# A change to a kernel

A Trainium2 kernel in raw Bass. Each change is traced through the code before it is run; then its result is given, and at the end why.

## The inputs

From the reference program:

~~~python
kernel_name = 'mk_adj_preln_d4_adj_r2_fb45a6'
~~~

The reference program's inputs, by name, type and shape:

~~~text
x: float32 [8, 1024, 128]
adj: int32 [8, 1024, 1024]
L0_gnn_W: float32 [256, 128]
L0_gnn_b: float32 [128]
L1_gnn_W_msg: float32 [128, 128]
L1_gnn_W_upd: float32 [128, 128]
L1_gnn_bias: float32 [128]
L2_gnn_W: float32 [128, 128]
L2_gnn_a: float32 [1, 256]
L3_gnn_W: float32 [128, 128]
L3_gnn_a: float32 [1, 256]
~~~

## The kernel

This version passes the check below. Parts that the changes do not touch are left out, as marked.

~~~python
from contextlib import ExitStack
import numpy as np
import concourse.bass as bass
from concourse import mybir
DT = mybir.dt
ALU = mybir.AluOpType
ACT = mybir.ActivationFunctionType
AX = mybir.AxisListType
B, N, C = 8, 1024, 128
# ... lines 10 to 22 stand in the diff
    x_v = x.rearrange("b (t p) c -> b p t c", p=P)
    out_v = out.rearrange("b (t p) c -> b p t c", p=P)
    adj_v = adj.rearrange("b (t p) m -> b p t m", p=P)
    table = [nc.dram_tensor(f"h0_table{i}", [ROWS, C], f32, kind="Internal").ap() for i in range(2)]
    ctx = ExitStack()
    with ctx:
        def sb(name, shape, dt=f32):
            return ctx.enter_context(nc.sbuf_tensor(name, shape, dt))
        def ps(name, shape, dt=f32):
            return ctx.enter_context(nc.psum_tensor(name, shape, dt))
# ... lines 33 to 46 stand in the diff
        zrow = sb("zrow", [1, C])
        w0_s = sb("w0_s", [P, 2, C])
        w1m_s, w1u_s, w2_s, w3_s = (sb(n, [P, C]) for n in ("w1m_s", "w1u_s", "w2_s", "w3_s"))
        w2t, w3t = sb("w2t", [P, C]), sb("w3t", [P, C])
# ... lines 51 to 83 stand in the diff
        split3 = sb("split3", [P, T, 3], bf16)
# ... lines 85 to 93 stand in the diff
        rsum = sb("rsum", [P, T])
        mean_s = sb("mean_s", [P, C])
        ps_d = ps("ps_d", [P, N])
        ps_z = ps("ps_z", [P, 2, HALF])
        ps_t = [ps(f"ps_t{i}", [P, N], f16) for i in range(2)]
        ps_zb = ps_z[0:6, 1, :].bitcast(bf16)
        s_w = sem("s_w")
        s_iota = sem("s_iota")
# ... lines 102 to 104 left out
        s_wsd = sem("s_wsd")
        s_wsc = sem("s_wsc")
# ... lines 107 to 113 stand in the diff
        s_idx = sem("s_idx")
        s_rows = [sem(f"s_rows{i}") for i in range(2)]
        s_pool = sem("s_pool")
# ... lines 117 to 126 left out
        s_hi, s_rest, s_mid, s_lo = sem("s_hi"), sem("s_rest"), sem("s_mid"), sem("s_lo")
# ... lines 128 to 134 stand in the diff
        s_sp = sem("s_sp")
# ... lines 136 to 139 left out
        s_peak = sem("s_peak")
        s_z = sem("s_z")
# ... lines 142 to 150 left out
        s_chain = sem("s_chain")
        block = ctx.enter_context(nc.Block())
        def over_graphs(eng, lead0, body, last):
            lead0()
            body(0, 0, None)
            with eng.Fori(0, (B - 2) // 2) as k:
                body(2 * k + 1, 1, 2 * k)
                body(2 * k + 2, 0, 2 * k + 1)
            body(B - 1, 1, B - 2)
            last()
        @block.sync
        def _(sp):
            for dst, src in ((w0_s[:, :, :], w0.rearrange("(k p) c -> p k c", p=P)), (w1m_s[:, :], w1m),
                             (w1u_s[:, :], w1u), (w2_s[:, :], w2), (w3_s[:, :], w3)):
                sp.dma_start(dst, src).then_inc(s_w, 16)
            for dst, src in ((a2_s, a2), (a3_s, a3)):
                sp.dma_start(dst[:, :], src.rearrange("a (k c) -> (a c) k", k=2), allow_slow_non_contiguous=True).then_inc(s_w, 16)
# ... lines 168 to 184 stand in the diff
            def lead0():
# ... lines 186 to 243 stand in the diff
            A_.activation(w2t[:, :], ps_d[:, 0:P], ACT.Copy).then_inc(s_wc, 1)
            A_.activation(w3t[:, :], ps_d[:, P:2 * P], ACT.Copy).then_inc(s_wc, 1)
# ... lines 246 to 261 stand in the diff
                act.wait_ge(s_pv, 2 * d + layer - 1)
                A_.activation(vmat[:, :, 0:C], ps_d[:, :].rearrange("p (t c) -> p t c", t=T), ACT.Copy)\
                  .then_inc(s_vm, 1)
            def exps(d, layer, half, m):
                one = layer == 2
# ... lines 267 to 270 left out
                slot = u % 2
                k1, k2 = (-1.0, -SLOPE) if one else (1.0, 1.0)
                act.wait_ge(s_z, zbase + (u + 1 if one else 2 * u + 1))
                A_.activation(e_s[half][:, m, :], ps_z[:, slot if one else 0, :], ACT.Exp, scale=k1,
                              bias=bias1[:, m:m + 1]).then_inc(s_e, 1)
                if not one:
# ... lines 277 to 283 stand in the diff
                    q = half * (T // 2) + n
# ... lines 285 to 327 stand in the diff
            def mark(ins):
                ins.then_inc(s_chain, 1)
                done[0] += 1
            def step(ins):
                mark(ins)
                dve.wait_ge(s_chain, done[0])
            def clear():
# ... lines 335 to 348 stand in the diff
            mark(V.tensor_scalar(mask_neg[:, :], ident[:, :], -MASK_GAIN, None, ALU.mult))
# ... lines 350 to 355 stand in the diff
            def norm(src, dst):
                for t in range(T):
                    mark(V.bn_stats(st[:, t, :], src[:, t, :]))
                dve.wait_ge(s_chain, done[0])
                for t in range(T):
                    mark(V.bn_aggr(mv[:, t, :], st[:, t, :]))
                dve.wait_ge(s_chain, done[0])
                step(V.tensor_scalar(var[:, :], mv[:, :, 1], EPS, None, ALU.add))
                step(V.tensor_scalar(y0[:, :].bitcast(i32), var[:, :].bitcast(i32), -0.5, 1597463007.0, ALU.mult, ALU.add))
                for _ in range(3):
                    step(V.scalar_tensor_tensor(t0[:, :], y0[:, :], -0.5, y0[:, :], ALU.mult, ALU.mult))
                    step(V.tensor_tensor(t0[:, :], t0[:, :], var[:, :], ALU.mult))
                    step(V.scalar_tensor_tensor(y0[:, :], t0[:, :], 1.5, y0[:, :], ALU.add, ALU.mult))
                for t in range(T - 1):
                    mark(V.tensor_scalar(dst[:, t, :], src[:, t, :], mv[:, t, 0:1], y0[:, t:t + 1],
                                         ALU.subtract, ALU.mult))
                t = T - 1
                return V.tensor_scalar(dst[:, t, :], src[:, t, :], mv[:, t, 0:1], y0[:, t:t + 1],
# ... lines 374 to 393 stand in the diff
                dve.wait_ge(s_pt, d + 1)
                V.tensor_copy(pool_t[:, :], ps_z[:, :, :]).then_inc(s_poolt, 1)
# ... lines 396 to 399 left out
                mark(V.scalar_tensor_tensor(x_s[:, :, :], upd[:, :, :], 0.0, x_s[:, :, :], ALU.max, ALU.add))
                dve.wait_ge(s_chain, done[0])
# ... lines 402 to 408 stand in the diff
                dve.wait_ge(s_mid, d + 1)
                V.tensor_tensor(lo[:, :, :], rest[:, :, :], mid[:, :, :], ALU.subtract).then_inc(s_lo, 1)
                dve.wait_ge(s_up, d + 1)
# ... lines 412 to 418 stand in the diff
                for t in range(T):
                    mark(V.scalar_tensor_tensor(upd[:, t, :], ps_z[:, t // 4, (t % 4) * C:(t % 4 + 1) * C],
                                                rdeg[:, t:t + 1], upd[:, t, :], ALU.mult, ALU.add))
                dve.wait_ge(s_chain, done[0])
                step(V.scalar_tensor_tensor(x_s[:, :, :], upd[:, :, :], 0.0, x_s[:, :, :], ALU.max, ALU.add))
            def parts(col, dst, at):
                step(V.tensor_copy(dst[:, :, at], col))
                step(V.tensor_tensor(left[:, :], col, dst[:, :, at], ALU.subtract))
                step(V.tensor_copy(dst[:, :, at + 1], left[:, :]))
                return V.tensor_tensor(dst[:, :, at + 2], left[:, :], dst[:, :, at + 1], ALU.subtract)
# ... lines 429 to 440 stand in the diff
                    step(V.tensor_scalar(left[:, :], att[:, :, C], 0.0, None, ALU.is_equal))
                    step(V.tensor_tensor(rsum[:, :], att[:, :, C], left[:, :], ALU.add))
# ... lines 443 to 452 left out
            def layer2_end(d):
                attended(d, 2)
                V.tensor_scalar(upd[:, :, :], att[:, :, 0:C], 0.0, None, ALU.min).then_inc(s_neg, 1)
# ... lines 456 to 472 stand in the diff
                step(V.tensor_scalar(zmax[:, :], wmax[:, :], -1.0, least[:, 0:1], ALU.add, ALU.add))
                step(V.tensor_tensor(zmax[:, :], zmax[:, :], sd[:, :, 0], ALU.add))
                step(V.scalar_tensor_tensor(peak[:, :], zmax[:, :], SLOPE, zmax[:, :], ALU.mult, ALU.max))
                mark(V.tensor_tensor(ucol[:, :], sd[:, :, 0], peak[:, :], ALU.subtract))
                V.scalar_tensor_tensor(vcol[:, :], sd[:, :, 0], SLOPE, peak[:, :], ALU.mult, ALU.subtract).then_inc(s_peak, 1)
                dve.wait_ge(s_peak, d + 1)
                dve.wait_ge(s_chain, done[0])
                step(parts(ucol[:, :], split6, 0))
                parts(vcol[:, :], split6, 3).then_inc(s_sp, 1)
            def layer3_end(d):
# ... lines 483 to 485 left out
                for t in range(T):
                    i = V.scalar_tensor_tensor(x_s[:, t, :], mean_s[:, :], empty[:, t:t + 1], x_s[:, t, :],
                                               ALU.mult, ALU.add)
                    if t < T - 1:
                        mark(i)
                    else:
# ... lines 492 to 555 stand in the diff
        def _(pe):
            mm = nc.tensor.matmul
            pe.wait_ge(s_w, 16 * 9)
            pe.wait_ge(s_const, 1)
            nc.tensor.transpose(ps_d[:, 0:P], w2_s[:, :], ident[:, :]).then_inc(s_wt, 1)
            nc.tensor.transpose(ps_d[:, P:2 * P], w3_s[:, :], ident[:, :]).then_inc(s_wt, 1)
            pe.wait_ge(s_wc, 2)
            mm(ps_d[:, 0:2], w2t[:, :], a2_s[:, :], start=True, stop=True).then_inc(s_wsd, 1)
            mm(ps_d[:, 2:4], w3_s[:, :], a3_s[:, :], start=True, stop=True).then_inc(s_wsd, 1)
            pe.wait_ge(s_wsc, 2)
            def transposes(src, dst):
                for t in range(T):
                    last = nc.tensor.transpose(dst(t), src[:, t, :], ident[:, :])
                return last
            def to_d(t):
# ... lines 571 to 580 stand in the diff
                for t in range(T):
# ... lines 582 to 595 stand in the diff
                pe.wait_ge(s_htc, 3 * d + layer)
            def project(dst, w):
# ... lines 598 to 612 stand in the diff
                h_transposes(d, layer)
                for t in range(T):
                    mm(ps_z[:, 0, 2 * t:2 * t + 2], h_t[:, t * P:(t + 1) * P], wsd, start=True, stop=True)
                project(to_d, w).then_inc(s_pv, 1)
            def part_rows(value, split, n):
                pe.wait_ge(s_sp, value)
                for t in range(T):
# ... lines 620 to 629 stand in the diff
                    pe.wait_ge(s_em, 32 * d + (layer - 2) * 16 + (half + 1) * T)
                o = 16 * d + (layer - 2) * 8 + q
                if q >= 2:
                    pe.wait_ge(s_oc, o - 1)
                for m in range(T):
# ... lines 635 to 669 stand in the diff
                    sums(d, 3, 1, n)
                pe.wait_ge(s_oc, 16 * d + 15)
# ... lines 672 to 687 stand in the diff
    import concourse.bacc as bacc
# ... lines 689 to 699 left out
~~~

## The check

Each version is built for the chip and then run in the instruction-level simulator with its race detector on. The run must end, and the outputs must be finite and agree with the reference within bounds. A version can fail by a data race, a semaphore race, a deadlock, NaN or inf, wrong values, a read of memory that it has not written, or a refusal by the build. The simulator fills memory that was never written with NaN and refuses most reads of bytes that still belong to an earlier tile.

## Change 1, to the kernel above

~~~diff
--- before.py
+++ after.py
@@ -10,13 +10,19 @@
 P = 128
 T = N // P
 S = 25
-ROUNDS = (S + 7) // 8
+SLOTS = S
+ROUNDS = (SLOTS + 7) // 8
+K8 = 8 * ROUNDS
+MEM = 4
+Q = N // MEM
+PAT = 2 ** MEM
+CODE = 128
 HALF = N // 2
 SLOPE = 0.2
 EPS = 1e-5
 FP8_BIG = 2.0 ** 15
 MASK_GAIN = 2.0 ** 85
-ROWS = N + 1
+ROWS = Q * PAT + 1
 def build(nc, x, adj, w0, b0, w1m, w1u, b1, w2, a2, w3, a3, out):
     f32, f16, bf16, i32, u32, fp8 = DT.float32, DT.float16, DT.bfloat16, DT.int32, DT.uint32, DT.float8e5
     V, A_, G = nc.vector, nc.scalar, nc.gpsimd
@@ -33,14 +39,20 @@
         def sem(name):
             return ctx.enter_context(nc.semaphore(name))
         part_i = sb("part_i", [P, P], i32)
-        col_i = sb("col_i", [P, N], i32)
+        group_i = sb("group_i", [P, Q], i32)
+        member_i = sb("member_i", [P, 32], i32)
         part = sb("part", [P, P])
         ident = sb("ident", [P, P])
         ident16 = sb("ident16", [P, P], f16)
         mask_pos = sb("mask_pos", [P, P], bf16)
         mask_neg = sb("mask_neg", [P, P], bf16)
         identb = sb("identb", [P, P], bf16)
-        desc = sb("desc", [P, N], f16)
+        group = sb("group", [P, Q], f16)
+        member = sb("member", [P, 32])
+        weigh = sb("weigh", [P, 32], f16)
+        weigh_f = sb("weigh_f", [P, 32])
+        first_row = sb("first_row", [P, P], f16)
+        keep = sb("keep", [P, T, K8])
         sel_a = sb("sel_a", [P, P], bf16)
         sel_b = sb("sel_b", [P, P], bf16)
         inv_n = sb("inv_n", [P, P])
@@ -51,33 +63,47 @@
         a2_s, a3_s = sb("a2_s", [P, 2]), sb("a3_s", [P, 2])
         w2sd, w3sd = sb("w2sd", [P, 2]), sb("w3sd", [P, 2])
         b0_s, b1_s = sb("b0_s", [P, C]), sb("b1_s", [P, C])
-        adj_s = [sb(f"adj_s{i}", [P, T, N], f16) for i in range(2)]
-        mask = sb("mask", [P, T, N], fp8)
+        adj_s = sb("adj_s", [P, T, N], f16)
+        adj_l = sb("adj_l", [P, 4, N], f16)
+        adj_t = [sb(f"adj_t{i}", [P, T, N], f16) for i in range(2)]
+        mask = [sb(f"mask{i}", [P, T, N], fp8) for i in range(2)]
         x_lead = sb("x_lead", [P, T, C])
         x_s = sb("x_s", [P, T, C])
-        h0 = [sb(f"h0_{i}", [P, T, C]) for i in range(2)]
-        vals = sb("vals", [P, N], f16)
-        top = sb("top", [P, 8 * ROUNDS], f16)
-        idx = [sb(f"idx{i}", [P, 8 * ROUNDS], u32) for i in range(2)]
-        rows = [sb(f"rows{i}", [P, S, C]) for i in range(2)]
+        h0 = sb("h0", [P, T, C])
+        subsets = [sb(f"subsets{g}", [P, PAT, C]) for g in range(2)]
+        code_s = [sb(f"code_s{i}", [P, Q]) for i in range(2)]
+        code = sb("code", [P, Q])
+        top = sb("top", [P, T, K8])
+        topi = sb("topi", [P, T, K8], i32)
+        cum = sb("cum", [P, T, K8])
+        idx = [sb(f"idx{i}", [P, T, K8], u32) for i in range(2)]
+        rows = [sb(f"rows{i}", [P, SLOTS, C]) for i in range(2)]
         pool = sb("pool", [P, T, C])
-        pool_t = sb("pool_t", [P, N])
         h = sb("h", [P, T, C])
         h_t = sb("h_t", [P, N])
-        upd = sb("upd", [P, T, C])
-        hi, mid, lo = (sb(n, [P, T, C], bf16) for n in ("hi", "mid", "lo"))
-        rest = sb("rest", [P, T, C])
         vmat = sb("vmat", [P, T, C + 1])
         att = sb("att", [P, T, C + 1])
         e_s = [sb(f"e_s{i}", [P, T, HALF]) for i in range(2)]
-        e_two = [sb(f"e_two{i}", [P, HALF]) for i in range(2)]
-        rel = sb("rel", [P, N])
+        e_two = sb("e_two", [P, 2, HALF])
+        rel = e_two[:, :, :].rearrange("p a n -> p (a n)")
+        def in_e(i, k, dt=f32):
+            flat = e_s[i][:, :, :].rearrange("p t n -> p (t n)").bitcast(dt)
+            return flat[:, k * N:(k + 1) * N].rearrange("p (t c) -> p t c", t=T)
+        h0_d = in_e(0, 0)
+        pool_t = in_e(0, 1).rearrange("p t c -> p (t c)")
+        upd = in_e(1, 0)
+        rest = in_e(1, 1)
+        hi, mid, lo = (in_e(1, k, bf16) for k in (4, 5, 6))
+        def in_h(k):
+            flat = h[:, :, :].rearrange("p t c -> p (t c)").bitcast(i32)
+            return flat[:, k * T * K8:(k + 1) * T * K8].rearrange("p (t k) -> p t k", t=T)
+        subset, count, over, less = (in_h(k) for k in range(4))
         st = sb("st", [P, T, 6])
         mv = sb("mv", [P, T, 2])
         y0 = sb("y0", [P, T])
         t0 = sb("t0", [P, T])
         var = sb("var", [P, T])
-        degsum = sb("degsum", [P, T])
+        degsum = [sb(f"degsum{i}", [P, T]) for i in range(2)]
         rdeg = sb("rdeg", [P, T])
         sd = sb("sd", [P, T, 2])
         bias1, bias2 = sb("bias1", [P, T]), sb("bias2", [P, T])
@@ -85,9 +111,7 @@
         split6 = sb("split6", [P, T, 6], bf16)
         left = sb("left", [P, T])
         left2 = sb("left2", [P, T])
-        row_s = sb("row_s", [P, N], bf16)
-        row_r = sb("row_r", [P, N], bf16)
-        row_uv = sb("row_uv", [P, N], bf16)
+        row = sb("row", [P, N], bf16)
         least = sb("least", [P, 1])
         wmax, zmax, peak, ucol, vcol, empty = (sb(n, [P, T]) for n in
                                                ("wmax", "zmax", "peak", "ucol", "vcol", "empty"))
@@ -107,7 +131,14 @@
         s_zero = sem("s_zero")
         s_xl = sem("s_xl")
         s_xs = sem("s_xs")
-        s_adj = [sem(f"s_adj{i}") for i in range(2)]
+        s_adj = sem("s_adj")
+        s_lead = [sem(f"s_lead{i}") for i in range(2)]
+        s_lt = sem("s_lt")
+        s_at = sem("s_at")
+        s_code = sem("s_code")
+        s_codes = sem("s_codes")
+        s_coded = sem("s_coded")
+        s_h0d = sem("s_h0d")
         s_gate = sem("s_gate")
         s_h0 = sem("s_h0")
         s_tab = sem("s_tab")
@@ -128,7 +159,6 @@
         s_upd = sem("s_upd")
         s_msg = sem("s_msg")
         s_x1 = sem("s_x1")
-        s_tr = sem("s_tr")
         s_mask = sem("s_mask")
         s_pv = sem("s_pv")
         s_vm = sem("s_vm")
@@ -168,17 +198,20 @@
             for dst, src in ((b0_s, b0), (b1_s, b1)):
                 sp.dma_start(dst[:, :], src.rearrange("(a c) -> a c", a=1).broadcast_to([P, C])).then_inc(s_w, 16)
             def lead(b):
-                sp.wait_ge(s_h0, b)
-                sp.dma_start(x_lead[:, :, :], x_v[b]).then_inc(s_xl, 16)
+                sp.wait_ge(s_h0, 2 * b)
+                sp.dma_start(x_lead[:, :, :], x[b].rearrange("(p t) c -> p t c", t=T)).then_inc(s_xl, 16)
             def put_table(b, par):
-                sp.wait_ge(s_h0, b + 1)
-                sp.sem_inc(s_gate, 1)
-                if not (isinstance(b, int) and b < 2):
-                    sp.wait_ge(s_pool, T * (b - 1))
-                sp.dma_start(table[par][0:N, :].rearrange("(t p) c -> p t c", p=P), h0[par][:, :, :]).then_inc(s_tab, 16)
-            def dense_in(d):
+                for g in range(2):
+                    sp.wait_ge(s_h0, 2 * b + g + 1)
+                    sp.dma_start(table[par][0:Q * PAT, :].rearrange("(p g r) c -> g p (r c)", g=2, r=PAT)[g],
+                                 subsets[g][:, :, :]).then_inc(s_tab, 16)
+            def dense_in(d, par):
                 sp.wait_ge(s_out, 16 * d + 16)
                 sp.dma_start(x_s[:, :, :], x_v[d]).then_inc(s_xs, 16)
+                sp.wait_ge(s_tab, 32 * d + 32)
+                single = table[par][0:Q * PAT, :].rearrange("(t a r) c -> r a t c", a=P // MEM, r=PAT)
+                for m in range(MEM):
+                    sp.dma_start(h0_d[m:P:MEM], single[PAT // 2 >> m]).then_inc(s_h0d, 16)
             def dense_out(d):
                 sp.wait_ge(s_y, d + 1)
                 sp.dma_start(out_v[d], x_s[:, :, :]).then_inc(s_out, 16)
@@ -186,58 +219,75 @@
                 sp.sem_inc(s_out, 16)
                 sp.wait_ge(s_const, 1)
                 for i in range(2):
-                    sp.dma_start(table[i][N:ROWS, :], zrow[:, :]).then_inc(s_zero, 16)
+                    sp.dma_start(table[i][Q * PAT:ROWS, :], zrow[:, :]).then_inc(s_zero, 16)
                 lead(0)
                 put_table(0, 0)
             def body(b, par, d):
                 if d is not None:
-                    dense_in(d)
+                    dense_in(d, 1 - par)
                 if not (isinstance(b, int) and b == B - 1):
                     lead(b + 1)
                     put_table(b + 1, 1 - par)
                 if d is not None:
                     dense_out(d)
             def last():
-                dense_in(B - 1)
+                dense_in(B - 1, 1)
                 dense_out(B - 1)
             over_graphs(sp, lead0, body, last)
             sp.wait_ge(s_out, 16 * B + 16)
         @block.gpsimd
         def _(gp):
             G.iota(part_i[:, :], [[0, P]], base=0, channel_multiplier=1).then_inc(s_iota, 1)
-            G.iota(col_i[:, :], [[-1, N]], base=N, channel_multiplier=0).then_inc(s_iota, 1)
+            G.iota(group_i[:, :], [[-CODE, Q]], base=CODE * Q, channel_multiplier=0).then_inc(s_iota, 1)
+            G.iota(member_i[:, :], [[-MEM, 32]], base=0, channel_multiplier=1).then_inc(s_iota, 1)
             G.memset(ident[:, :], 0.0).then_inc(s_iota, 1)
-            gp.wait_ge(s_iota, 3)
+            gp.wait_ge(s_iota, 4)
             G.affine_select(out=ident[:, :], in_=ident[:, :], compare_op=ALU.not_equal, fill=1.0, base=0,
                             pattern=[[-1, P]], channel_multiplier=1).then_inc(s_iota, 1)
             def gate():
                 gp.sem_inc(s_gate, 1)
-            def load_adj(b, par):
-                gp.dma_start(adj_s[par][:, :, :], adj_v[b]).then_inc(s_adj[par], 16)
-            def gather(b, b_par, t):
+            def load_pair(b, i):
+                gp.dma_start(adj_l[:, i % 2 * 2:i % 2 * 2 + 2, :], adj_v[b][:, 2 * i:2 * i + 2, :])\
+                  .then_inc(s_lead[i % 2], 16)
+            def gather(b, par, t):
                 slot = t % 2
-                gp.wait_ge(s_idx, T * b + t + 1)
                 if not (isinstance(b, int) and T * b + t < 2):
                     gp.wait_ge(s_pool, T * b + t - 1)
+                    gate()
+                for r in range(SLOTS):
+                    gp.indirect_dma_start(rows[slot][:, r, :], None, table[par],
+                                          bass.IndirectOffsetOnAxis(ap=idx[par][:, t, r:r + 1], axis=0))\
+                      .then_inc(s_rows[slot], 16)
+            def pairs(b, i):
+                if not (isinstance(b, int) and b == 0 and i < 2):
+                    gp.wait_ge(s_lt, T * b + 2 * i - 2)
+                    gate()
+                load_pair(b, i)
+            def body(b, par, d):
+                more = not (isinstance(b, int) and b == B - 1)
+                if d is not None:
+                    gp.wait_ge(s_peak, d)
+                    gate()
+                    gp.dma_start(adj_s[:, :, :], adj_v[d]).then_inc(s_adj, 16)
+                if more:
+                    pairs(b + 1, 0)
+                    pairs(b + 1, 1)
+                gp.wait_ge(s_tab, 32 * b + 32)
                 gate()
-                for r in range(S):
-                    gp.indirect_dma_start(rows[slot][:, r, :], None, table[b_par],
-                                          bass.IndirectOffsetOnAxis(ap=idx[slot][:, r:r + 1], axis=0))\
-                      .then_inc(s_rows[slot], 16)
-            def body(b, par, d):
-                gp.wait_ge(s_tab, 16 * b + 16)
+                gp.wait_ge(s_idx, b + 1)
                 gate()
                 for t in range(T):
                     gather(b, par, t)
-                    if t == T - 2 and not (isinstance(b, int) and b == B - 1):
-                        if d is not None:
-                            gp.wait_ge(s_peak, d + 1)
-                            gate()
-                        load_adj(b + 1, 1 - par)
+                    if more and t in (1, 2):
+                        pairs(b + 1, t + 1)
             def lead0():
-                load_adj(0, 0)
                 gp.wait_ge(s_zero, 32)
-            over_graphs(gp, lead0, body, lambda: None)
+                for i in range(4):
+                    pairs(0, i)
+            def last():
+                gp.wait_ge(s_peak, B - 1)
+                gp.dma_start(adj_s[:, :, :], adj_v[B - 1]).then_inc(s_adj, 16)
+            over_graphs(gp, lead0, body, last)
         @block.scalar
         def _(act):
             act.wait_ge(s_wt, 2)
@@ -246,16 +296,28 @@
             act.wait_ge(s_wsd, 2)
             A_.activation(w2sd[:, :], ps_d[:, 0:2], ACT.Copy).then_inc(s_wsc, 1)
             A_.activation(w3sd[:, :], ps_d[:, 2:4], ACT.Copy).then_inc(s_wsc, 1)
-            def masks(d):
+            def lead_tile(b, par, k):
+                if k < T:
+                    act.wait_ge(s_lt, T * b + k + 1)
+                    A_.activation(adj_t[par][:, :, k * P:(k + 1) * P],
+                                  ps_t[k % 2][:, :].rearrange("p (j n) -> p j n", j=T), ACT.Copy).then_inc(s_at, 1)
+                if k > 0:
+                    act.wait_ge(s_code, T * b + k)
+                    if k > 2:
+                        act.sem_inc(s_gate, 1)
+                        act.wait_ge(s_coded, T * b + k - 2)
+                    A_.activation(code_s[(k - 1) % 2][:, :], ps_t[(k - 1) % 2][:, :].bitcast(f32)[:, Q:2 * Q],
+                                  ACT.Copy).then_inc(s_codes, 1)
+            def masks(b, par):
+                act.wait_ge(s_at, T * b + T)
+                act.sem_inc(s_gate, 1)
                 for m in range(T):
-                    act.wait_ge(s_tr, T * d + m + 1)
-                    act.sem_inc(s_gate, 1)
-                    A_.activation(mask[:, m, :], ps_t[m % 2][:, :], ACT.Copy, scale=FP8_BIG, bias=-FP8_BIG, saturate=False,
-                                  accum_out=degsum[:, m:m + 1]).then_inc(s_mask, 1)
+                    A_.activation(mask[par][:, m, :], adj_t[par][:, m, :], ACT.Copy, scale=FP8_BIG, bias=-FP8_BIG,
+                                  saturate=False, accum_out=degsum[par][:, m:m + 1]).then_inc(s_mask, 1)
             def relu_t(d, layer):
                 act.wait_ge(s_ht, 3 * d + layer)
                 A_.activation(h_t[:, :], ps_d[:, :], ACT.Relu).then_inc(s_htc, 1)
-            def rows_of(n, value, row, count):
+            def rows_of(n, value):
                 act.wait_ge(s_spt, value)
                 A_.activation(row[0:n, :], ps_zb[0:n, :], ACT.Copy).then_inc(s_row, 1)
             def vmats(d, layer):
@@ -277,7 +339,7 @@
                     act.wait_ge(s_z, zbase + 2 * u + 2)
                 if u >= 2:
                     act.wait_ge(s_em, tile - 1)
-                A_.activation(e_two[slot][:, :], ps_z[:, slot if one else 1, :], ACT.Exp, scale=k2,
+                A_.activation(e_two[:, slot, :], ps_z[:, slot if one else 1, :], ACT.Exp, scale=k2,
                               bias=bias2[:, m:m + 1]).then_inc(s_e, 1)
             def sums(d, layer, half):
                 for n in range(T // 2):
@@ -285,43 +347,58 @@
                     act.wait_ge(s_o, 16 * d + (layer - 2) * 8 + q + 1)
                     A_.activation(att[:, q, :], ps_d[:, (q % 2) * HALF:(q % 2) * HALF + C + 1], ACT.Copy)\
                       .then_inc(s_oc, 1)
-            def attention(d, layer):
+            def attention(d, layer, b, par):
                 for m in range(T):
                     exps(d, layer, 0, m)
+                    if m in (1, 5) and b is not None and (layer == 2 or m < 6):
+                        lead_tile(b, par, (2 if layer == 2 else 6) + m // 4)
                 for m in range(T):
                     exps(d, layer, 1, m)
+                    if b is not None and (m == 1 or m == 5 and layer == 2):
+                        lead_tile(b, par, (4 if layer == 2 else 8) + m // 4)
                     if m % 2 == 1:
                         n = m // 2
                         act.wait_ge(s_o, 16 * d + (layer - 2) * 8 + n + 1)
                         A_.activation(att[:, n, :], ps_d[:, (n % 2) * HALF:(n % 2) * HALF + C + 1], ACT.Copy)\
                           .then_inc(s_oc, 1)
                 sums(d, layer, 1)
-            def dense(d):
+            def dense(d, b, par):
                 act.wait_ge(s_pt, d + 1)
                 A_.activation(h_t[:, :], ps_d[:, :], ACT.Copy).then_inc(s_h0t, 1)
-                masks(d)
+                if b is not None:
+                    lead_tile(b, par, 0)
                 relu_t(d, 1)
                 act.wait_ge(s_hm, d + 1)
                 A_.activation(hi[:, :, :], ps_z[:, :, :], ACT.Copy).then_inc(s_hi, 1)
                 act.wait_ge(s_rest, d + 1)
                 A_.activation(mid[:, :, :], rest[:, :, :], ACT.Copy).then_inc(s_mid, 1)
+                if b is not None:
+                    lead_tile(b, par, 1)
                 relu_t(d, 2)
                 vmats(d, 2)
-                rows_of(3, 3 * d + 1, row_s, 3)
-                attention(d, 2)
+                rows_of(3, 3 * d + 1)
+                attention(d, 2, b, par)
                 act.wait_ge(s_neg, d + 1)
                 A_.activation(upd[:, :, :], upd[:, :, :], ACT.Exp).then_inc(s_exp, 1)
                 relu_t(d, 3)
                 vmats(d, 3)
-                rows_of(3, 3 * d + 2, row_r, 3)
-                rows_of(6, 3 * d + 3, row_uv, 6)
-                attention(d, 3)
+                rows_of(3, 3 * d + 2)
+                rows_of(6, 3 * d + 3)
+                attention(d, 3, b, par)
                 act.wait_ge(s_mean, d + 1)
                 A_.activation(mean_s[:, :], ps_d[:, 0:C], ACT.Copy).then_inc(s_meanc, 1)
             def body(b, par, d):
+                masks(b, par)
+                more = not (isinstance(b, int) and b == B - 1)
                 if d is not None:
-                    dense(d)
-            over_graphs(act, lambda: None, body, lambda: dense(B - 1))
+                    dense(d, b + 1 if more else None, 1 - par)
+                else:
+                    for k in range(T + 1):
+                        lead_tile(b + 1, 1 - par, k)
+            def lead0():
+                for k in range(T + 1):
+                    lead_tile(0, 0, k)
+            over_graphs(act, lead0, body, lambda: dense(B - 1, None, None))
         @block.vector
         def _(dve):
             done = [0]
@@ -335,14 +412,18 @@
                 dve.wait_ge(s_chain, done[0])
                 dve.sem_clear(s_chain)
                 done[0] = 0
-            dve.wait_ge(s_iota, 4)
+            dve.wait_ge(s_iota, 5)
             mark(V.memset(zrow[:, :], 0.0))
             mark(V.memset(inv_n[:, :], 1.0 / N))
             mark(V.memset(vmat[:, :, C:C + 1], 1.0))
-            for row in (row_s, row_r, row_uv):
-                mark(V.memset(row[:, :], 0.0))
+            mark(V.memset(row[:, :], 0.0))
             mark(V.tensor_copy(part[:, :], part_i[:, :]))
-            mark(V.tensor_copy(desc[:, :], col_i[:, :]))
+            mark(V.tensor_copy(group[:, :], group_i[:, :]))
+            mark(V.tensor_copy(member[:, :], member_i[:, :]))
+            mark(V.memset(keep[:, :, 0:1], 0.0))
+            mark(V.memset(keep[:, :, 1:K8], 1.0))
+            for g in range(2):
+                mark(V.memset(subsets[g][:, 0, :], 0.0))
             mark(V.tensor_copy(ident16[:, :], ident[:, :]))
             mark(V.tensor_copy(identb[:, :], ident[:, :]))
             mark(V.tensor_scalar(mask_pos[:, :], ident[:, :], MASK_GAIN, None, ALU.mult))
@@ -350,6 +431,12 @@
             dve.wait_ge(s_chain, done[0])
             mark(V.tensor_scalar(sel_a[:, :], part[:, :], 3.0, None, ALU.is_lt))
             step(V.tensor_scalar(sel_b[:, :], part[:, :], 3.0, None, ALU.is_ge))
+            mark(V.tensor_scalar(first_row[:, :], part[:, :], 1.0, None, ALU.is_lt))
+            step(V.tensor_scalar(weigh_f[:, :], member[:, :], 0.0, 24.0, ALU.is_equal, ALU.mult))
+            for m in range(1, MEM):
+                step(V.tensor_scalar(weigh[:, :], member[:, :], float(m), 16.0 + (PAT // 2 >> m), ALU.is_equal, ALU.mult))
+                step(V.tensor_tensor(weigh_f[:, :], weigh_f[:, :], weigh[:, :], ALU.add))
+            step(V.tensor_copy(weigh[:, :], weigh_f[:, :]))
             step(V.scalar_tensor_tensor(sel_b[:, :], part[:, :], 6.0, sel_b[:, :], ALU.is_lt, ALU.mult))
             V.memset(left[:, :], 0.0).then_inc(s_const, 1)
             dve.wait_ge(s_w, 16 * 9)
@@ -374,20 +461,45 @@
                                        ALU.subtract, ALU.mult)
             def lead(b, par):
                 dve.wait_ge(s_xl, 16 * b + 16)
-                step(norm(x_lead, h0[par]))
-                V.tensor_scalar(h0[par][:, :, :], h0[par][:, :, :], 0.0, None, ALU.max).then_inc(s_h0, 1)
-            def indices(b, par, t):
-                if t == 0:
-                    dve.wait_ge(s_adj[par], (b // 2 + 1) * 16 if isinstance(b, int) else (b - par) * 8 + 16)
-                dve.wait_ge(s_rows[t % 2], 16 * S * (T // 2 * b + t // 2))
-                step(V.tensor_tensor(vals[:, :], adj_s[par][:, t, :], desc[:, :], ALU.mult))
+                step(norm(x_lead, h0))
+                if not (isinstance(b, int) and b == 0):
+                    dve.wait_ge(s_tab, 32 * b)
+                for g in range(2):
+                    sub = subsets[g]
+                    for m in range(MEM):
+                        mark(V.tensor_scalar(sub[:, PAT // 2 >> m, :], h0[:, MEM * g + m, :], 0.0, None, ALU.max))
+                    dve.wait_ge(s_chain, done[0])
+                    step(V.tensor_tensor(sub[:, 3, :], sub[:, 1, :], sub[:, 2, :], ALU.max))
+                    step(V.tensor_tensor(sub[:, 5:8, :], sub[:, 1:4, :], sub[:, 4:5, :].broadcast_to([P, 3, C]), ALU.max))
+                    V.tensor_tensor(sub[:, 9:16, :], sub[:, 1:8, :], sub[:, 8:9, :].broadcast_to([P, 7, C]), ALU.max)\
+                     .then_inc(s_h0, 1)
+            def tops(b, t):
+                dve.wait_ge(s_codes, T * b + t + 1)
+                V.scalar_tensor_tensor(code[:, :], ps_t[t % 2][:, :].bitcast(f32)[:, 0:Q], 0.0, code_s[t % 2][:, :],
+                                       ALU.is_gt, ALU.mult).then_inc(s_coded, 1)
+                dve.wait_ge(s_coded, T * b + t + 1)
+                dve.sem_inc(s_gate, 1)
                 for r in range(ROUNDS):
-                    step(V.max(top[:, 8 * r:8 * r + 8], vals[:, :]))
+                    step(V.max(top[:, t, 8 * r:8 * r + 8], code[:, :]))
                     if r < ROUNDS - 1:
-                        step(V.match_replace(vals[:, :], top[:, 8 * r:8 * r + 8], vals[:, :], 0.0))
-                V.tensor_scalar(idx[t % 2][:, :], top[:, :], -1.0, float(N), ALU.mult, ALU.add).then_inc(s_idx, 1)
+                        step(V.match_replace(code[:, :], top[:, t, 8 * r:8 * r + 8], code[:, :], 0.0))
+            def indices(b, par):
+                step(V.tensor_copy(topi[:, :, :], top[:, :, :]))
+                mark(V.tensor_scalar(subset[:, :, :], topi[:, :, :], PAT - 1, None, ALU.bitwise_and))
+                step(V.tensor_scalar(count[:, :, :], topi[:, :, :], 4, 7, ALU.arith_shift_right, ALU.bitwise_and))
+                mark(V.tensor_scalar(topi[:, :, :], topi[:, :, :], 3, 0xFFF0, ALU.arith_shift_right, ALU.bitwise_and))
+                step(V.tensor_tensor_scan(cum[:, :, :].rearrange("p t k -> p (t k)"), keep[:, :, :].rearrange("p t k -> p (t k)"),
+                                          count[:, :, :].rearrange("p t k -> p (t k)"), 0.0, ALU.mult, ALU.add))
+                for i in range(1, MEM + 1):
+                    step(V.tensor_scalar(over[:, :, :], cum[:, :, :], float(S + i), None, ALU.is_ge))
+                    step(V.tensor_tensor(less[:, :, :], subset[:, :, :], over[:, :, :], ALU.subtract))
+                    step(V.tensor_tensor(subset[:, :, :], subset[:, :, :], less[:, :, :], ALU.bitwise_and))
+                step(V.tensor_scalar(topi[:, :, :], topi[:, :, :], -1.0, float(Q * PAT), ALU.mult, ALU.add))
+                if not (isinstance(b, int) and b < 2):
+                    dve.wait_ge(s_pool, T * (b - 1))
+                V.tensor_tensor(idx[par][:, :, :], topi[:, :, :], subset[:, :, :], ALU.add).then_inc(s_idx, 1)
             def pooled(b, t):
-                dve.wait_ge(s_rows[t % 2], 16 * S * (T // 2 * b + t // 2 + 1))
+                dve.wait_ge(s_rows[t % 2], 16 * SLOTS * (T // 2 * b + t // 2 + 1))
                 V.tensor_reduce(pool[:, t, :], rows[t % 2][:, :, :].rearrange("p r c -> p c r"), AX.X, ALU.max)\
                  .then_inc(s_pool, 1)
             def layer0(d):
@@ -402,7 +514,7 @@
             def normed(d, layer):
                 norm(x_s, h).then_inc(s_h, 1)
                 dve.wait_ge(s_chain, done[0])
-            def layer1(d):
+            def layer1(d, par):
                 dve.wait_ge(s_hi, d + 1)
                 V.tensor_tensor(rest[:, :, :], ps_z[:, :, :].rearrange("p a (t c) -> p (a t) c", t=T // 2), hi[:, :, :],
                                 ALU.subtract).then_inc(s_rest, 1)
@@ -412,7 +524,7 @@
                 step(V.tensor_tensor(upd[:, :, :], ps_d[:, :].rearrange("p (t c) -> p t c", t=T),
                                      b1_s[:, None, :].broadcast_to([P, T, C]), ALU.add))
                 dve.wait_ge(s_mask, T * d + T)
-                step(V.tensor_scalar(rdeg[:, :], degsum[:, :], 1.0 / FP8_BIG, float(N), ALU.mult, ALU.add))
+                step(V.tensor_scalar(rdeg[:, :], degsum[par][:, :], 1.0 / FP8_BIG, float(N), ALU.mult, ALU.add))
                 step(V.tensor_scalar(rdeg[:, :], rdeg[:, :], 1.0, None, ALU.max))
                 step(V.reciprocal(rdeg[:, :], rdeg[:, :]))
                 dve.wait_ge(s_msg, d + 1)
@@ -429,12 +541,14 @@
             def logits(d, layer):
                 dve.wait_ge(s_pv, 2 * d + layer - 1)
                 step(V.tensor_copy(sd[:, :, :], ps_z[:, 0, 0:2 * T].rearrange("p (t k) -> p t k", k=2)))
-            def combine(d, layer):
+            def combine(d, layer, b):
                 for u in range(2 * T):
                     half, m = u // T, u % T
                     dve.wait_ge(s_e, 64 * d + (layer - 2) * 32 + 2 * u + 2)
-                    V.tensor_tensor(e_s[half][:, m, :], e_s[half][:, m, :], e_two[u % 2][:, :],
+                    V.tensor_tensor(e_s[half][:, m, :], e_s[half][:, m, :], e_two[:, u % 2, :],
                                     ALU.min if layer == 2 else ALU.max).then_inc(s_em, 1)
+                    if b is not None and u % 4 == 1 and (layer == 2 or u < 12):
+                        tops(b, (1 if layer == 2 else 5) + u // 4)
             def attended(d, layer):
                 dve.wait_ge(s_oc, 16 * d + (layer - 1) * 8)
                 if layer == 2:
@@ -456,17 +570,18 @@
                 dve.wait_ge(s_exp, d + 1)
                 step(V.scalar_tensor_tensor(upd[:, :, :], att[:, :, 0:C], 0.0, upd[:, :, :], ALU.max, ALU.add))
                 step(V.scalar_tensor_tensor(x_s[:, :, :], upd[:, :, :], -1.0, x_s[:, :, :], ALU.add, ALU.add))
-            def layer3_peaks(d, par):
+            def layer3_peaks(d):
                 logits(d, 3)
                 mark(V.tensor_copy(bias1[:, :], sd[:, :, 1]))
                 mark(V.tensor_scalar(bias2[:, :], sd[:, :, 1], SLOPE, None, ALU.mult))
                 parts(sd[:, :, 1], split3, 0).then_inc(s_sp, 1)
                 dve.wait_ge(s_rb, d + 1)
                 step(V.tensor_reduce(least[:, :], ps_d[:, :], AX.X, ALU.min))
-                step(V.tensor_scalar(rel[:, :], ps_d[:, :], least[:, 0:1], 1.0, ALU.subtract, ALU.add))
-                for t in range(T):
-                    mark(V.tensor_tensor_reduce(out=e_s[t // 4][:, 2 * (t % 4):2 * (t % 4) + 2, :], in0=adj_s[par][:, t, :],
-                                                in1=rel[:, :], scale=1.0, scalar=0.0, op0=ALU.mult,
+                step(V.tensor_scalar(rel, ps_d[:, :], least[:, 0:1], 1.0, ALU.subtract, ALU.add))
+                dve.wait_ge(s_adj, 16 * d + 16)
+                for t in range(T):
+                    mark(V.tensor_tensor_reduce(out=e_s[t // 4][:, 2 * (t % 4):2 * (t % 4) + 2, :], in0=adj_s[:, t, :],
+                                                in1=rel, scale=1.0, scalar=0.0, op0=ALU.mult,
                                                 op1=ALU.max, accum_out=wmax[:, t:t + 1]))
                 dve.wait_ge(s_chain, done[0])
                 mark(V.tensor_scalar(empty[:, :], wmax[:, :], 0.5, None, ALU.is_lt))
@@ -492,64 +607,57 @@
                         i.then_inc(s_y, 1)
                 dve.wait_ge(s_chain, done[0])
             def body(b, par, d):
-                last = isinstance(b, int) and b == B - 1
+                more = not (isinstance(b, int) and b == B - 1)
+                nxt = b + 1 if more else None
                 if d is None:
                     for t in range(T):
-                        if t >= 2:
-                            pooled(b, t - 2)
-                            indices(b, par, t)
-                    pooled(b, T - 2)
+                        tops(nxt, t)
+                    for t in range(T - 2):
+                        pooled(b, t)
                 else:
                     layer0(d)
                     normed(d, 1)
-                    layer1(d)
+                    layer1(d, 1 - par)
+                    if more:
+                        tops(nxt, 0)
                     pooled(b, 0)
-                    indices(b, par, 2)
                     normed(d, 2)
                     pooled(b, 1)
-                    indices(b, par, 3)
                     layer2_logits(d)
-                    combine(d, 2)
+                    combine(d, 2, nxt)
                     pooled(b, 2)
-                    indices(b, par, 4)
                     layer2_end(d)
                     normed(d, 3)
                     pooled(b, 3)
-                    indices(b, par, 5)
-                    layer3_peaks(d, 1 - par)
+                    layer3_peaks(d)
                     pooled(b, 4)
-                    indices(b, par, 6)
-                    combine(d, 3)
+                    combine(d, 3, nxt)
                     pooled(b, 5)
-                    indices(b, par, 7)
                     layer3_end(d)
-                    pooled(b, 6)
-                if not last:
-                    lead(b + 1, 1 - par)
-                    indices_lead(b + 1, 1 - par, 0)
+                if more:
+                    indices(nxt, 1 - par)
+                    lead(nxt, 1 - par)
+                pooled(b, T - 2)
                 pooled(b, T - 1)
-                if not last:
-                    indices(b + 1, 1 - par, 1)
                 clear()
-            def indices_lead(b, par, t):
-                indices(b, par, t)
             def lead0():
+                for t in range(T):
+                    tops(0, t)
+                indices(0, 0)
                 lead(0, 0)
-                indices(0, 0, 0)
-                indices(0, 0, 1)
                 clear()
             def finish():
                 d = B - 1
                 layer0(d)
                 normed(d, 1)
-                layer1(d)
+                layer1(d, 1)
                 normed(d, 2)
                 layer2_logits(d)
-                combine(d, 2)
+                combine(d, 2, None)
                 layer2_end(d)
                 normed(d, 3)
-                layer3_peaks(d, 1)
-                combine(d, 3)
+                layer3_peaks(d)
+                combine(d, 3, None)
                 layer3_end(d)
             over_graphs(dve, lead0, body, finish)
         @block.tensor
@@ -571,10 +679,34 @@
                 return ps_d[:, t * P:(t + 1) * P]
             def to_z(t):
                 return ps_z[:, t // 4, (t % 4) * P:(t % 4 + 1) * P]
+            def lead_tile(b, par, k):
+                if k < T:
+                    if k % 2 == 0:
+                        i = k // 2
+                        pe.wait_ge(s_lead[i % 2], 32 * b + 16 * (i // 2) + 16)
+                    if not (isinstance(b, int) and T * b + k < 2):
+                        pe.wait_ge(s_coded, T * b + k - 1)
+                    for j in range(T):
+                        last = nc.tensor.transpose(ps_t[k % 2][:, j * P:(j + 1) * P],
+                                                   adj_l[:, k % 4, j * P:(j + 1) * P], ident16[:, :])
+                    last.then_inc(s_lt, 1)
+                if k > 0:
+                    n = k - 1
+                    codes = ps_t[n % 2][:, :].bitcast(f32)
+                    pe.wait_ge(s_at, T * b + n + 1)
+                    for j in range(T):
+                        at = adj_t[par][:, j, n * P:(n + 1) * P]
+                        mm(codes[:, 32 * j:32 * j + 32], at, weigh[:, :], start=True, stop=True)
+                    for j in range(T):
+                        at = adj_t[par][:, j, n * P:(n + 1) * P]
+                        mm(codes[:, Q + 32 * j:Q + 32 * j + 32], at, weigh[:, :], start=True, stop=False)
+                        last = mm(codes[:, Q + 32 * j:Q + 32 * j + 32], first_row[:, :], group[:, 32 * j:32 * j + 32],
+                                  start=False, stop=True)
+                    last.then_inc(s_code, 1)
             def layer0(d, par):
                 pe.wait_ge(s_pool, T * d + T)
-                pe.wait_ge(s_h0, d + 1)
-                transposes(h0[par], to_d)
+                pe.wait_ge(s_h0d, 64 * d + 64)
+                transposes(h0_d, to_d)
                 transposes(pool, to_z).then_inc(s_pt, 1)
                 pe.wait_ge(s_h0t, d + 1)
                 pe.wait_ge(s_poolt, d + 1)
@@ -582,14 +714,6 @@
                     mm(to_d(t), h_t[:, t * P:(t + 1) * P], w0_s[:, 0, :], start=True, stop=False)
                     last = mm(to_d(t), pool_t[:, t * P:(t + 1) * P], w0_s[:, 1, :], start=False, stop=True)
                 last.then_inc(s_p0, 1)
-            def masks(d, par):
-                for m in range(T):
-                    if m >= 2:
-                        pe.wait_ge(s_mask, T * d + m - 1)
-                    for n in range(T):
-                        last = nc.tensor.transpose(ps_t[m % 2][:, n * P:(n + 1) * P],
-                                                   adj_s[par][:, n, m * P:(m + 1) * P], ident16[:, :])
-                    last.then_inc(s_tr, 1)
             def h_transposes(d, layer):
                 pe.wait_ge(s_h, 3 * d + layer)
                 transposes(h, to_d).then_inc(s_ht, 1)
@@ -598,15 +722,16 @@
                 for t in range(T):
                     last = mm(dst(t), h_t[:, t * P:(t + 1) * P], w, start=True, stop=True)
                 return last
-            def layer1(d, par):
+            def layer1(d):
                 h_transposes(d, 1)
                 project(to_z, w1m_s[:, :]).then_inc(s_hm, 1)
                 project(to_d, w1u_s[:, :]).then_inc(s_up, 1)
+                pe.wait_ge(s_adj, 16 * d + 16)
                 pe.wait_ge(s_lo, d + 1)
                 for j in range(T):
                     for i in range(T):
                         for k, part_k in enumerate((hi, mid, lo)):
-                            last = mm(to_z(j), adj_s[par][:, i, j * P:(j + 1) * P], part_k[:, i, :],
+                            last = mm(to_z(j), adj_s[:, i, j * P:(j + 1) * P], part_k[:, i, :],
                                       start=(i == 0 and k == 0), stop=(i == T - 1 and k == 2))
                 last.then_inc(s_msg, 1)
             def attention_in(d, layer, w, wsd):
@@ -620,10 +745,10 @@
                     last = nc.tensor.transpose(ps_zb[0:n, t * P:(t + 1) * P], split[:, t, 0:n], identb[:, :])
                 last.then_inc(s_spt, 1)
                 pe.wait_ge(s_row, value)
-            def unit(slot, gain, sel, row, half, m):
+            def unit(par, slot, gain, sel, row, half, m):
                 at = slice(half * HALF, (half + 1) * HALF)
                 mm(ps_z[:, slot, :], sel[:, :], row[:, at], start=True, stop=False)
-                mm(ps_z[:, slot, :], gain[:, :], mask[:, m, at], start=False, stop=True).then_inc(s_z, 1)
+                mm(ps_z[:, slot, :], gain[:, :], mask[par][:, m, at], start=False, stop=True).then_inc(s_z, 1)
             def sums(d, layer, half, n):
                 q = half * (T // 2) + n
                 if n == 0:
@@ -635,35 +760,39 @@
                     last = mm(ps_d[:, (q % 2) * HALF:(q % 2) * HALF + C + 1], e_s[half][:, m, n * P:(n + 1) * P],
                               vmat[:, m, :], start=(m == 0), stop=(m == T - 1))
                 last.then_inc(s_o, 1)
-            def layer2(d):
+            def layer2(d, par, b):
                 attention_in(d, 2, w2_s[:, :], w2sd[:, :])
                 part_rows(3 * d + 1, split3, 3)
                 pe.wait_ge(s_vm, 2 * d + 1)
                 for u in range(2 * T):
                     if u >= 2:
                         pe.wait_ge(s_e, 64 * d + 2 * (u - 1))
-                    unit(u % 2, mask_neg, sel_a, row_s, u // T, u % T)
+                    unit(par, u % 2, mask_neg, sel_a, row, u // T, u % T)
+                    if b is not None and u % 4 == 1:
+                        lead_tile(b, par, 2 + u // 4)
                     if u >= T + 1 and u % 2 == 1:
                         sums(d, 2, 0, (u - T) // 2)
                 for n in range(T // 2):
                     sums(d, 2, 1, n)
-            def layer3(d):
+            def layer3(d, par, b):
                 attention_in(d, 3, w3t[:, :], w3sd[:, :])
                 part_rows(3 * d + 2, split3, 3)
                 pe.wait_ge(s_vm, 2 * d + 2)
                 for half in range(2):
                     last = mm(ps_d[:, half * HALF:(half + 1) * HALF], sel_a[:, :],
-                              row_r[:, half * HALF:(half + 1) * HALF], start=True, stop=True)
+                              row[:, half * HALF:(half + 1) * HALF], start=True, stop=True)
                 last.then_inc(s_rb, 1)
                 part_rows(3 * d + 3, split6, 6)
                 for u in range(2 * T):
                     e = 64 * d + 32 + 2 * u
                     if u >= 1:
                         pe.wait_ge(s_e, e - 1)
-                    unit(0, mask_pos, sel_a, row_uv, u // T, u % T)
+                    unit(par, 0, mask_pos, sel_a, row, u // T, u % T)
                     if u >= 1:
                         pe.wait_ge(s_e, e)
-                    unit(1, mask_pos, sel_b, row_uv, u // T, u % T)
+                    unit(par, 1, mask_pos, sel_b, row, u // T, u % T)
+                    if b is not None and u % 4 == 1 and u < 12:
+                        lead_tile(b, par, 6 + u // 4)
                     if u >= T + 1 and u % 2 == 1:
                         sums(d, 3, 0, (u - T) // 2)
                 for n in range(T // 2):
@@ -672,16 +801,26 @@
                 for m in range(T):
                     last = mm(ps_d[:, 0:C], inv_n[:, :], vmat[:, m, 0:C], start=(m == 0), stop=(m == T - 1))
                 last.then_inc(s_mean, 1)
-            def dense(d, par):
+            def dense(d, par, b):
                 layer0(d, par)
-                masks(d, par)
-                layer1(d, par)
-                layer2(d)
-                layer3(d)
+                if b is not None:
+                    lead_tile(b, par, 0)
+                layer1(d)
+                if b is not None:
+                    lead_tile(b, par, 1)
+                layer2(d, par, b)
+                layer3(d, par, b)
             def body(b, par, d):
+                more = not (isinstance(b, int) and b == B - 1)
                 if d is not None:
-                    dense(d, 1 - par)
-            over_graphs(pe, lambda: None, body, lambda: dense(B - 1, 1))
+                    dense(d, 1 - par, b + 1 if more else None)
+                else:
+                    for k in range(T + 1):
+                        lead_tile(b + 1, 1 - par, k)
+            def lead0():
+                for k in range(T + 1):
+                    lead_tile(0, 0, k)
+            over_graphs(pe, lead0, body, lambda: dense(B - 1, 1, None))
 _INS = ["x", "adj", "L0_gnn_W", "L0_gnn_b", "L1_gnn_W_msg", "L1_gnn_W_upd", "L1_gnn_bias", "L2_gnn_W",
         "L2_gnn_a", "L3_gnn_W", "L3_gnn_a"]
 def kernel(**inputs):
~~~

### Trace

1. The diff, hunk by hunk.
 - Constants: SLOTS 25, ROUNDS 4, K8 32, MEM 4, Q 256, PAT 16, ROWS 4097.
 - Buffers: `group`, `member`, `weigh`, `first_row`, `keep`, `adj_l`, `adj_t`, two `mask`, one `h0`, two `subsets`, `code*`, `top`/`topi`/`cum`. Views: `in_e` over `e_s`, `in_h` over `h`, `rel` over `e_two`. One `row`.
 - Semaphores: `s_lead`, `s_lt`, `s_at`, `s_code`, `s_codes`, `s_coded`, `s_h0d` enter; `s_tr` leaves; `s_adj` becomes single.
 - SP: `put_table` sends two subset DMAs and loses its `s_pool` wait; `dense_in` also reads the table into `h0_d`.
 - Pool: adjacency arrives as four pairs per graph, interleaved with gathers; `adj_s` is loaded later.
 - ACT, DVE, PE: a `lead_tile`/`tops` pipeline through `ps_t` runs for graph b+1.

2. Space, since the buffers grow a lot. The large ones in bytes per partition are adj_s 16384, adj_l 8192, adj_t 32768, mask 16384, subsets 16384, rows 25600, e_s 32768, e_two 4096, the two [P,T,C+1] tiles 8256, and seven 4 KiB tiles (x_lead, x_s, h0, pool, h, h_t; only six, so 24576). These give 185408. Weights and biases w0_s to b1_s take 5152. Code, top, topi, cum, idx and code_s take 8192. Row 2048, constants from part_i to zrow 7360, small tails 784 + 196 + 32 + 512. The total is 209684. The Trainium skill's SBUF page leaves about 208 KiB usable, so about 3,100 bytes remain. About thirty small tensors rounded to 32 bytes cost under 1 KiB. It fits.

3. Views. `in_e(i,k)` f32 k=0,1 covers bytes 0 to 8191; bf16 k=4,5,6 covers 8192 to 14335 of 16384, so they are disjoint. `in_h(k)` uses 4·256 of 1024 words of `h`. `h0_d` is written after `sp.wait_ge(s_out, 16 * d + 16)`, which follows the previous graph's `s_y`, after the layer 3 sums were copied. `rel` is read by the wmax ops, and `dve.wait_ge(s_chain, done[0])` precedes split6, which gates the layer 3 exps. No overlap in time is found there.

4. Code arithmetic. `member` is p − 4c, so weights are 24, 20, 18, 17; four members sum to 79, below CODE 128. `group` holds 128·(256−g), exact in f16 up to 32768. `topi >> 3 & 0xFFF0` gives 16·(256−g), since the remainder (79>>3 = 9) is masked. Then −x + 4096 gives 16g, and an empty slot gives 4096, the zero row. The trimming loop removes the lowest bit when cum ≥ 25+i, i = 1..4, which drops the highest members first; a group wholly past 25 loses all four. Table rows are (2p+g)·16+r with x_lead node 8p+4g+m, which agrees. The values are right.

5. Does the removed wait `sp.wait_ge(s_pool, T * (b - 1))` leave the table overwrite loose? DVE `indices(b)` waits `s_pool` at T·(b−1) before `lead(b)` gives `s_h0`, and the put needs `s_h0` 2b+1. The read by `dense_in(b-2)` is covered by `s_h0d` → PE → `s_pt` → DVE `layer0`. Gathers and dense read are both ordered. For `subsets`, `dve.wait_ge(s_tab, 32 * b)` covers reuse and also keeps graph b's increments from mixing with b−1's.

6. PSUM, `ps_t` one bank each. Transposes of tile k wait `s_coded` T·b+k−1; code matmuls wait `s_at`; ACT reads after `s_code`; DVE reads after `s_codes`. Accesses to one bank are therefore serial. Each two-matmul group closes before the next start=True, so cleared bits harm nothing.

7. The start-up pipeline, lead0. Pool issues pairs 0 and 1 for graph 0; pair 2 waits `s_lt` ≥ 2, pair 3 waits `s_lt` ≥ 4. PE tiles 0 and 1 use pair 0, tile 2 waits `s_coded` ≥ 1 from `tops(0, 0)`. DVE runs `tops(0, t)` for 8 tiles with no pooling between. `s_lt`, `s_at`, `s_code`, `s_codes`, `s_coded` all reach 8. `s_lead[0]` = `s_lead[1]` = 32. Then `indices(0,0)` gives `s_idx` 1 and `lead(0,0)` gives `s_h0` 2; `s_tab` reaches 32. This part drains.

8. First body, b=0, d=None. DVE runs
 `for t in range(T): tops(nxt, t)` and only then `for t in range(T - 2): pooled(b, t)`.
 Pool runs `pairs(1, 0)` (`s_lt` ≥ 6) and `pairs(1, 1)` (`s_lt` ≥ 8), both met, then the `s_tab` 32 and `s_idx` 1 waits, then the gather loop:
 t=0 has no pool wait. t=1 has none, then `pairs(1, 2)` waits `s_lt` ≥ 10, met by tiles 0 and 1 of graph 1. t=2: `gather` comes first, and `T * b + t < 2` is false, so `gp.wait_ge(s_pool, 1)`. Only after it comes `pairs(1, 3)`.

9. Can `s_pool` reach 1? Its only printed increment is in `pooled`; lead0 calls none. The first is `pooled(0, 0)`, after `tops(1, 7)`. `tops(1, 6)` waits `s_codes` ≥ 15, which ACT gives in `lead_tile(1, 1, 7)` after `s_code` ≥ 15. PE gives that in tile k=7, after k=6, whose first line waits `s_lead[1]` ≥ 32·1 + 16·1 + 16 = 64. Increments on `s_lead[1]` so far are 32 from graph 0 and 16 from pair 1, so 48. The missing 16 is pair 3, held behind Pool's `s_pool` wait.

10. Is there another way round? `load_pair` is called only from `pairs`, on the Pool queue, in program order with the wait. PE sits at `s_lead[1]`, ACT at its next tile wait, DVE at `s_codes` 15, Pool at `s_pool` 1. SP holds in `put_table(1, 1)` for `s_h0` 3, which DVE gives after its `indices`. No engine can move: the cycle Pool → DVE → ACT → PE → Pool is closed on every schedule.

11. Steady bodies differ: `pooled(b, 0)` follows only `tops(nxt, 0)`, so pair 3 would be released in time. The fault lies in the first body alone, but every run crosses it.

12. Legality of new operands: transposes are f16 into f16 PSUM, indirect DMAs and the casting adjacency loads are on Pool, and Pool touches no PSUM. The put pairs a [P, 2048] view with [P, 16, 128], equal in element count; the Trainium skill does not say whether a builder minds. Nothing seen is refused for certain.

13. Weighing. Space, views, arithmetic, table reuse and banks close. The circular wait of steps 8 to 10 is certain and comes in the first body, before any output. The forecast is a hang, with `s_pool` at 0 and `s_lead[1]` at 48. The small remainder is a build refusal or an earlier race report.

Verdict before the run: it deadlocks (chance of passing: 4 in 100).

### Result

The version deadlocked.

~~~text
DeadlockException: Deadlock detected!
simulate(): machine quiescent with 7 timeline(s) still parked — deadlock:
  Core 0: PL waits for DVE, DVE waits for ACT, ACT waits for PE, PE waits for PL.
  The program has branches, so an instruction said to be still to come may never run.
  Core 0: PL is stuck at I-368 (EventSemaphore, just before kernel.py:258): s_pool (Sem125) is 0 and must be >= 1. DVE I-4750 (TensorReduce, kernel.py:503) would add 1, but comes 30 instructions after I-4696, where DVE is stuck; 31 more instructions would add to it.
  Core 0: DVE is stuck at I-4696 (TensorScalarPtr, kernel.py:478): s_codes (Sem116) is 13 and must be >= 14. ACT I-2927 (Activation, kernel.py:309) would add 1, but comes 2 instructions after I-2923, where ACT is stuck; 18 more instructions would add to it.
  Core 0: ACT is stuck at I-2923 (Activation, kernel.py:302): s_lt (Sem113) is 14 and must be >= 15. PE I-7543 (Matmult, kernel.py:690) would add 1, but comes 8 instructions after I-7535, where PE is stuck; 17 more instructions would add to it.
  Core 0: PE is stuck at I-7535 (EventSemaphore, just before kernel.py:690): s_lead1 (Sem112) is 48 and must be >= 64. PL I-446 (DMACopy, kernel.py:250) would add 16, but comes 52 instructions after I-368, where PL is stuck; 4 more instructions would add to it.
  Core 0: SP is stuck at I-74 (DMACopy, kernel.py:206): s_h0 (Sem120) is 2 and must be >= 3. DVE I-4856 (TensorTensor, kernel.py:474) would add 1, but comes 97 instructions after I-4696, where DVE is stuck; 5 more instructions would add to it.
~~~

## Trying a fix

Steps 8 to 10 found this cycle: `s_pool` 0 of 1 holds pair 3, leaving PE at `s_lead1` 48 of 64. DVE parks at `s_codes` 13 of 14, earlier than step 9 says. One pooling before the first body's `tops` must supply the count; the loads stay early.

~~~diff
--- before.py
+++ after.py
@@ -611,7 +611,8 @@
                 nxt = b + 1 if more else None
                 if d is None:
+                    pooled(b, 0)
                     for t in range(T):
                         tops(nxt, t)
-                    for t in range(T - 2):
+                    for t in range(1, T - 2):
                         pooled(b, t)
                 else:
~~~

`pooled(0, 0)` needs only the first gather, whose waits on `s_lt`, `s_tab` and `s_idx` are met by the lead-in. It raises `s_pool` to 1, so pair 3 follows once `s_lt` reaches 12, before any wait for `s_pool` 2. Counts and space stay the same. Steady bodies already pool before their later tiles. The remaining risk is a race or wrong value in code that the hang kept from running. Chance of passing: 83 in 100.

The patched version passed the check.

The pass confirms that the circular wait is gone and that no other fault fails this check; the patched version was not run on a chip. The patch cures the fault and keeps the change. "must" is too strong: pooling between `tops(1, 4)` and `tops(1, 5)` would also do, as would `pairs(b + 1, 3)` ahead of gather 2. It gives up the overlap of the first `tops` with gather 0.

## Why change 1 failed

The deciding rule comes from the code: each queue runs in order, so an increment placed behind a wait cannot help to satisfy that wait, and here no other queue issues the missing load.

Before the change, one `load_adj` fetched the whole next graph. The vector engine first asked for that graph in `indices_lead`, after `pooled(b, T - 2)`. Every pooling that the gathers ahead of the load waited for therefore came before any use of the load.

A chip would hang too (not run); the Trainium skill's page on debugging hangs names unsatisfiable semaphore waits as a cause.

The trace in hindsight. The forecast was right, and steps 8 and 9 decided it.

Step 9 follows the chain through a wait that exists, "`tops(1, 6)` waits `s_codes` ≥ 15", but it is not the first one that blocks. The vector engine stops one tile earlier, at `tops(1, 5)`, because `lead_tile` for k=6 on the tensor engine and on ACT waits before it handles tile 5's codes. Step 10 is wrong by the same tile in "DVE at `s_codes` 15". The cycle is unchanged.

Step 12 rested on unseen builder behaviour. The failing version got through the build and into simulation. The patched version, which differs from it only in the order of the first body's poolings, settles the space, view-overlap, code-arithmetic and operand doubts for this check.

To carry over. When loads for the next item are interleaved on one queue with gathers that wait for a consumer, walk the special first body separately. Check that no release which such a wait needs depends, directly or through other engines, on a load queued behind that wait.
